# A change to a kernel

A Trainium2 kernel in raw Bass. Each change is traced through the code before it is run; then its result is given, and at the end why.

## The inputs

From the reference program:

~~~python
kernel_name = 'mk_flamingo_gated_d4_seqx_r4_6bbbd5'
~~~

The reference program's inputs, by name, type and shape:

~~~text
x: float32 [8, 256, 256]
ctx_1024: float32 [8, 77, 256]
mask_BxSxS2_bf1: bool [8, 256, 77]
g_xattn: float32 [4]
g_ffn: float32 [4]
L0_xattn_Wq: float32 [256, 256]
L0_xattn_bq: float32 [256]
L0_xattn_Wk: float32 [256, 256]
L0_xattn_bk: float32 [256]
L0_xattn_Wv: float32 [256, 256]
L0_xattn_bv: float32 [256]
L0_xattn_Wo: float32 [256, 256]
L0_xattn_bo: float32 [256]
L0_ffn_router_w: float32 [256, 8]
L0_ffn_router_b: float32 [8]
L0_ffn_sw1: float32 [256, 512]
L0_ffn_sb1: float32 [512]
L0_ffn_sw2: float32 [512, 256]
L0_ffn_sb2: float32 [256]
L0_ffn_rw1: float32 [8, 256, 512]
L0_ffn_rb1: float32 [8, 512]
L0_ffn_rw2: float32 [8, 512, 256]
L0_ffn_rb2: float32 [8, 256]
L1_xattn_Wq: float32 [256, 1024]
L1_xattn_Wkv: float32 [256, 2048]
L1_xattn_Wo: float32 [1024, 256]
L1_xattn_null_kv: float32 [2, 64]
L1_xattn_q_scale: float32 [64]
L1_xattn_k_scale: float32 [64]
L1_xattn_ln_in_g: float32 [256]
L1_xattn_ln_in_b: float32 [256]
L1_xattn_ln_ctx_g: float32 [256]
L1_xattn_ln_ctx_b: float32 [256]
L1_xattn_ln_out_g: float32 [256]
L1_xattn_ln_out_b: float32 [256]
L1_ffn_Wr: float32 [256, 8]
L1_ffn_br: float32 [8]
L1_ffn_W1: float32 [8, 256, 1024]
L1_ffn_b1: float32 [8, 1024]
L1_ffn_W2: float32 [8, 1024, 256]
L1_ffn_b2: float32 [8, 256]
L2_xattn_Wq: float32 [256, 1024]
L2_xattn_bq: float32 [1024]
L2_xattn_Wk: float32 [256, 1024]
L2_xattn_bk: float32 [1024]
L2_xattn_Wv: float32 [256, 1024]
L2_xattn_bv: float32 [1024]
L2_xattn_Wo: float32 [1024, 256]
L2_xattn_bo: float32 [256]
L2_ffn_gate_W: float32 [8, 256]
L2_ffn_gate_b: float32 [8]
L2_ffn_wi_W: float32 [1024, 256]
L2_ffn_wi_b: float32 [1024]
L2_ffn_wo_W: float32 [256, 1024]
L2_ffn_wo_b: float32 [256]
L2_ffn_lora_A: float32 [8, 4, 256]
L2_ffn_lora_B: float32 [8, 1024, 4]
L3_xattn_Wq: float32 [256, 256]
L3_xattn_bq: float32 [256]
L3_xattn_Wk: float32 [256, 256]
L3_xattn_bk: float32 [256]
L3_xattn_Wv: float32 [256, 256]
L3_xattn_bv: float32 [256]
L3_xattn_Wo: float32 [256, 256]
L3_xattn_bo: float32 [256]
L3_ffn_gate_w: float32 [8, 256]
L3_ffn_gate_bias: float32 [8]
L3_ffn_w1: float32 [8, 256, 256]
L3_ffn_w3: float32 [8, 256, 256]
L3_ffn_w2: float32 [8, 256, 256]
L3_ffn_sw1: float32 [512, 256]
L3_ffn_sw3: float32 [512, 256]
L3_ffn_sw2: float32 [256, 512]
~~~

## The kernel

This version passes the check below. Parts that the changes do not touch are left out, as marked.

~~~python
from contextlib import ExitStack
import concourse.bass as bass
import numpy as np
from concourse import mybir
F32 = mybir.dt.float32
F32R = mybir.dt.float32r
U8 = mybir.dt.uint8
I32 = mybir.dt.int32
ACT = mybir.ActivationFunctionType
ALU = mybir.AluOpType
AX = mybir.AxisListType
P = 128
NBATCH = 8
# ... lines 14 to 20 left out
HEADS = 16
GROUP = 4
GROUPS = HEADS // GROUP
# ... lines 24 to 71 left out
def build(nc, dram, out, stages):
    with ExitStack() as whole:
# ... lines 74 to 83 left out
        psum = whole.enter_context(nc.psum_tensor("psum", [P, 8, BANK], F32))
# ... lines 85 to 97 left out
        before, ones = resident("before", [P, P]), resident("ones", [P, P])
# ... lines 99 to 116 left out
        for (_, a), (_, f), following in zip(attentions, expert_layers, [n for kind, n in attentions[1:]] + [None]):
            with ExitStack() as pair:
                front = front_part(env, pair, f)
                with ExitStack() as scope:
                    attention_layer(env, scope, a, front)
                clear_semaphores()
                with ExitStack() as scope:
                    ffn_layer(env, scope, f, following, front)
# ... lines 125 to 178 left out
def rows_part(env, n, sb, xn, depth, bank, stated):
# ... lines 180 to 201 left out
    def power(pool, k, tiles):
# ... lines 203 to 258 left out
    return dict(load=load, load_late=load_late, variance=variance, power=power, normalise=normalise,
# ... lines 260 to 271 left out
def context_part(env, n, sb, work, weights_loaded, rows):
# ... lines 273 to 386 left out
    def gpsimd(pool):
        if own:
            rows["power"](pool, 0, slice(0, TILES))
        if hd == 16:
            rows["power"](pool, 0, slice(0, TILES))
            nc.gpsimd.memset(values[:, :, :, hd:64 - hd], 0.0).then_inc(sems["cleared"], 1)
        for b in range(NBATCH if own else 0):
# ... lines 394 to 396 left out
            if b == 2:
                rows["power"](pool, 1, slice(0, TILES))
# ... lines 399 to 475 left out
    def keys_out(act):
# ... lines 477 to 480 left out
        for j, (w, c, half) in enumerate(k_list):
# ... lines 482 to 490 left out
            elif hd == 16:
                dst, bias = (kT, bk) if w is wk else (kr, bkr)
# ... lines 493 to 640 left out
def front_part(env, pair, n):
# ... lines 642 to 648 left out
    def sb(nm, shape, dt=F32):
        return pair.enter_context(nc.sbuf_tensor(f"{name}_{nm}", shape, dt))
# ... lines 651 to 673 left out
    if row is not None:
# ... lines 675 to 711 left out
    def power(pool, b):
# ... lines 713 to 767 left out
    f.update(load=load, store=store, variance=variance, power=power, normalise=normalise, turn=turn,
             turned_out=turned_out, route=route, logits_out=logits_out, turned_left=sems["staged"],
             logits_left=sems["logits_out"], gate_row=gate_row if row is not None else None, add_row=add_row)
    return f
def ffn_layer(env, scope, n, following, front):
# ... lines 773 to 777 left out
    t = dict(front=front, last=following is None)
    if routed:
        t["xn_all"] = front["xn_all"]
# ... lines 781 to 788 left out
    t["work"] = {"ctxnT": sb("spare", [P, DC * NBATCH * CTX])} if following is not None and own_follows(n) else {}
    r_sync, r_vector = (find_rows if routed else choose_low_rank)(env, scope, n, t)
    e_sync, e_gpsimd, e_tensor, e_scalar, e_vector, credits = (routed_experts if routed else experts)(env, scope, n, t)
    tables = (lambda name, shape, dt=F32: sb(f"c_{name}", shape, dt)) if routed else carve(
        front["xn_ring"][:].rearrange("p r t d -> p (r t d)"))
    if following is not None:
        rows = rows_part(env, following, tables, *t["rows_places"](ATTN[following]), t["stated"])
    ahead = t["ahead"] = None if following is None else context_part(env, following, tables, t["work"], False, rows)
# ... lines 797 to 865 left out
def find_rows(env, scope, n, t):
    cfg = FFN[n]
    nc, dram, psum, tg = env["nc"], env["dram"], env["psum"], env["tg"]
    before, ones, counting, marks, codes = (env[k] for k in ("before", "ones", "counting", "marks", "codes"))
    name, E = cfg["name"], cfg["experts"]
    gate = tg[:, 4 + n:5 + n]
    gates, logits, rb = t["gates"], t["front"]["logits"], t["front"]["rb"]
# ... lines 873 to 923 left out
    def place_rows(dve, step):
# ... lines 925 to 929 left out
        while d < TILES:
            step.did(nc.vector.tensor_copy(other[:, 0:d, :], have[:, 0:d, :]))
            step.then(nc.vector.tensor_tensor(other[:, d:, :], have[:, d:, :], have[:, 0:TILES - d, :], ALU.add))
            have, other, d = other, (behind if have is totals else have), 2 * d
# ... lines 934 to 1012 left out
def choose_low_rank(env, scope, n, t):
# ... lines 1014 to 1019 left out
    choose = Choice(env, n, sb, sems, t["front"]["logits"])
# ... lines 1021 to 1024 left out
    def vector(dve):
# ... lines 1026 to 1029 left out
        nc.vector.tensor_tensor(um[:].rearrange("p t (e r) -> p t e r", r=cfg["lora"]),
                                t["front"]["low_rank"][:].rearrange("p t (e r) -> p t e r", r=cfg["lora"]),
                                choose.oh1[:].unsqueeze(3).to_broadcast(with_r), ALU.mult).then_inc(sems["masked"], 1)
    return sync, vector
def experts(env, scope, n, t):
    cfg = FFN[n]
    nc, dram, psum, x, ident, front = env["nc"], env["dram"], env["psum"], env["x"], env["ident"], t["front"]
    name, U = cfg["name"], cfg["units"]
    HC = UNIT // P
    xT, xh, xl, uh, ul = front["xT"], t["xh"], t["xl"], t["uh"], t["ul"]
# ... lines 1040 to 1043 left out
    w1raw, w2raw = ([front[f"{k}raw{u}"] for u in range(U)] for k in ("w1", "w2"))
# ... lines 1045 to 1048 left out
    hh, hl = sb("hh", [P, 2, HC, CHUNK], F32R), front["hl"]
# ... lines 1050 to 1222 left out
def routed_experts(env, scope, n, t):
# ... lines 1224 to 1232 left out
    FIRST = (NBATCH // 2 + (shared == 1)) if shared else 0
    HEAD = range(0, FIRST)
    TAIL = range(FIRST, NBATCH if shared else 0)
    SUMS_AT = FIRST - 1 if shared == 1 else 5
# ... lines 1237 to 1251 left out
    w1s, w2s, b1s = (t["front"].get(k) for k in ("w1s", "w2s", "b1s"))
    xT_all = t["front"]["xT"]
# ... lines 1254 to 1369 left out
    def gpsimd(pool):
# ... lines 1371 to 1384 left out
        for j in range(2 * TILES):
            if j >= RING:
                pool.wait_ge(sems["combined"], j - RING + 1)
            if rows and j >= 8 and j % 4 == 0:
                rows["power"](pool, j // 4 - 2, batch_tiles(j // 4 - 2))
# ... lines 1390 to 1393 left out
        for b in range(NBATCH - 2 if rows else NBATCH, NBATCH):
            rows["power"](pool, b, batch_tiles(b))
    def tensor(pe):
# ... lines 1397 to 1435 left out
        def shared_blocks(blocks, v0, r0):
            order = [(b, u) for b in blocks for u in range(shared)]
            for j in range(len(order) + 1):
# ... lines 1439 to 1441 left out
                if blocks is HEAD and j == 1:
                    t["count_chosen"](pe)
                if blocks is HEAD and j == SUMS_AT:
# ... lines 1445 to 1676 left out
def attention_layer(env, scope, n, front):
# ... lines 1678 to 1691 left out
    with ExitStack() as part:
        attend(env, part, n, t, front)
def first_rows_and_keys(env, scope, n):
# ... lines 1695 to 1702 left out
    before, ones, counting, marks, codes = (env[k] for k in ("before", "ones", "counting", "marks", "codes"))
# ... lines 1704 to 1710 left out
    with nc.Block() as block:
# ... lines 1712 to 1724 left out
            sp.dma_start(before[:], dram["before"]).then_inc(sems["tables_in"], 16)
# ... lines 1726 to 1730 left out
        def _(pool):
# ... lines 1732 to 1734 left out
            for b in range(NBATCH):
                rows["power"](pool, b, batch_tiles(b))
# ... lines 1737 to 1765 left out
        @block.vector
        def _(dve):
            here["key_scales"](dve)
            for b in range(NBATCH + 1):
                if b < NBATCH:
                    dve.wait_ge(x_in[b], 16)
                    for tile in range(b * TPB, (b + 1) * TPB):
                        nc.vector.bn_stats(env["stats"][:, tile, :], x[:, tile, :]).then_inc(sems["stated"], 1)
                    rows["variance"](dve, b, batch_tiles(b))
                if b >= 1:
                    rows["normalise"](dve, b - 1, b - 1)
            for j in range(NBATCH):
                here["values_out"](dve, j)
            step = Step(dve, sems["chain"])
            dve.wait_ge(sems["iota_out"], 1)
            step.did(nc.vector.tensor_scalar(marks[:], counting[:, 0:MARKS], float(P), None, ALU.mult))
            step.then(nc.vector.tensor_scalar(position[:], counting[:, P:P + 1], 1.0, None, ALU.add))
            step.then(nc.vector.tensor_scalar(codes[:], counting[:, 0:2 * TILES], float(P), position[:], ALU.mult, ALU.add))
            step.then(nc.vector.tensor_scalar(counting[:, 0:P], counting[:, 0:P], -float(P), None, ALU.add))
def attend(env, scope, n, t, front):
    cfg = ATTN[n]
    nc, dram, psum, x, ident, tg = env["nc"], env["dram"], env["psum"], env["x"], env["ident"], env["tg"]
    name, hd, keys, inner, NC = cfg["name"], cfg["hd"], cfg["keys"], t["inner"], t["NC"]
    xT, keysT, values = t["xT"], t["keysT"], t["values"]
    rope, own, mask = cfg["rope"], cfg["l2norm"], cfg["mask"]
    small = hd == 16
    gate = tg[:, n:n + 1]
    HALF = HEADS // 2
    STEPS = 2 * TPB
    GROUPS = NBATCH * STEPS
    CH = NC // 2
    def group(g):
        b, r = divmod(g, STEPS)
        return b, r // TPB, r % TPB
    def sb(nm, shape, dt=F32):
        return scope.enter_context(nc.sbuf_tensor(f"{name}_{nm}_sb", shape, dt))
    wq, wo = t["wq"], sb("wo", [P, NC, D])
    added_row = sb("added_row", [P, D])
    qT = [sb(f"qT{i}", [P, NC, SEQ]) for i in range(2)]
    shifted = None if own else [sb(f"shifted{i}", [P, HALF, keys]) for i in range(2)]
    probs = [sb(f"probs{i}", [P, HALF, keys]) for i in range(2)]
    probsT = [sb(f"probsT{i}", [keys, HALF, SEQ]) for i in range(2)]
    top = [sb(f"top{i}", [P, HALF]) for i in range(2)]
    totals = [sb(f"total{i}", [P, HALF]) for i in range(2)]
    inv = [sb(f"inv{i}", [P, HALF]) for i in range(2)] if small else None
    inv_of = [sb(f"inv_of{i}", [P, TPB, HALF, hd]) for i in range(2)] if small else None
    inv_T = sb("inv_T", [P, SEQ]) if small else None
    attT = sb("attT", [P, NC, SEQ])
    loads = []
    if own:
        q_scale = sb("q_scale", [P, 1])
        of_head = sb("of_head", [P, 2])
        spread = sb("spread", [P, 2, 32])
        q2 = [sb(f"q2{i}", [P, CH, SEQ]) for i in range(2)]
        sq_rows = sb("sq_rows", [P, SEQ])
        qss = sb("qss", [P, TPB, HALF])
        qrn = [sb(f"qrn{i}", [P, TPB, HALF]) for i in range(2)]
        y_all = sb("y_all", [P, TILES, D])
        gain, out_rows = sb("gain", [P, D]), sb("out_rows", [P, 2, D])
        loads += [(out_rows[:], dram[f"{name}_ln_out"].partition_broadcast(P)), (q_scale[:], dram[f"{name}_q_scale"]), (of_head[:], dram["of_head"])]
    else:
        bq, bo = sb("bq", [P, NC]), sb("bo", [P, D])
        loads += [(bq[:], dram[f"{name}_bq"]), (bo[:], dram[f"{name}_bo"].partition_broadcast(P))]
    if rope:
        wqr, bqr = t["wqr"], sb("bqr", [P, NC])
        q_raw, qr = sb("q_raw", [P, NC, SEQ]), sb("qr", [P, NC, SEQ])
        cos, sin = sb("cosq", [P, SEQ]), sb("sinq", [P, SEQ])
        loads += [(bqr[:], dram[f"{name}_bqr"]), (cos[:], dram["cos"]),
                  (sin[:], dram["sin"])]
    if mask == "window":
        window, seen, seen_gate = sb("window", [P, TPB, CTX]), sb("seen", [P, TPB]), sb("seen_gate", [P, TPB])
        loads += [(window[:], dram["window"]), (seen[:], dram["seen"])]
    if mask == "given":
        mask8, mask_cap = sb("mask8", [P, TILES, CTX], U8), sb("mask_cap", [P, TILES, CTX])
        loads += [(mask8[:], dram["mask"])]
    sems = {k: env["sem"](f"{name}l_{k}") for k in (
        "loaded", "made", "q_ready", "q_out", "q_done", "sq_ready", "sq_copied", "sq_turned", "sq_out", "q_inverted",
        "scored", "s_free", "chain", "shift", "exped", "probs", "turned", "pt_out", "multiplied", "att_out",
        "y_ready", "y_out", "inv_spread", "inv_out", "topped", "row_added", "gated_row", "wo_in", "stats", "var_done", "rstd_done", "applied", "gained", "added")}
    NQ = (2 if rope else 1) * max(1, NC // 2)
# ... lines 1846 to 1852 stand in the diff
    def squares_at(s):
        h = (s + 4) // 2
        return h if own and s % 2 == 0 and 0 <= h < 2 * NBATCH else None
    def scores_at(s):
        return s + 2 if 0 <= s + 2 < GROUPS else None
    def norm_at(s):
        return s + 1 if 0 <= s + 1 < GROUPS else None
    def turn_at(s):
        return s if 0 <= s < GROUPS else None
    def values_at(s):
# ... lines 1863 to 1876 stand in the diff
            uses.append(("q", queries_at(s)[0] * NQ + queries_at(s)[1]))
        if squares_at(s) is not None:
            uses += [("square", squares_at(s)), ("square_turned", squares_at(s))]
        if values_at(s) is not None:
            uses += [("values", values_at(s) * AV + m) for m in range(AV)]
        if output_at(s) is not None:
            uses.append(("output", output_at(s)))
        if rows_at(s) is not None:
            uses.append(("rows", rows_at(s)))
        if logits_at(s) is not None:
            uses.append(("logits", logits_at(s)))
    place = {use: k for k, use in enumerate(uses)}
    left_by = {"q": sems["q_out"], "square": sems["sq_copied"], "square_turned": sems["sq_out"], "values": sems["att_out"],
               "output": sems["y_out"], "rows": front["turned_left"], "logits": front["logits_left"]}
    def spare(kind, k):
        return psum[:, 6 + place[kind, k] % 2, :]
    def take_spare(pe, kind, k):
        before = place[kind, k] - 2
        if before >= 0:
            pe.wait_ge(left_by[uses[before][0]], uses[before][1] + 1)
        return spare(kind, k)
    def score_banks(g):
        return psum[:, 2 * (g % 2):2 * (g % 2) + 2, 0:4 * keys].rearrange("p b (h k) -> p b h k", k=keys)
    scores_read = "exped" if own else "s_free" if mask else "shift"
    NB_ = 2
    split = lambda v: v[:].rearrange("p (b h) k -> p b h k", b=NB_)
    wide = [P, NB_, HALF // NB_, keys]
    each = lambda v: v.rearrange("p (b h) -> p b h", b=NB_).unsqueeze(3).to_broadcast(wide)
    with nc.Block() as block:
        @block.sync
        def _(sp):
            for dst, src in loads:
                sp.dma_start(dst, src).then_inc(sems["loaded"], 16)
            sp.dma_start(wo[:], dram[f"{name}_wo"]).then_inc(sems["wo_in"], 16)
            front["load"](sp)
            front["store"](sp)
        @block.tensor
        def _(pe):
            def queries(b, j):
                w = wqr if rope and j >= NQ // 2 else wq
                bank = take_spare(pe, "q", b * NQ + j)
                for s in range(2):
                    c = (2 * j + s) % NC
                    for k in range(DC):
                        last = nc.tensor.matmul(bank[:, s * SEQ:(s + 1) * SEQ], w[:, k, c * P:(c + 1) * P],
                                                xT[:, k, b * SEQ:(b + 1) * SEQ], start=(k == 0), stop=(k == DC - 1))
                last.then_inc(sems["q_ready"], 1)
            def squares(h):
                pe.wait_ge(sems["q_out"], 2 * h + 2)
                if h == 0:
                    pe.wait_ge(sems["made"], 2)
                bank = take_spare(pe, "square", h)
                for c in range(CH):
                    last = nc.tensor.matmul(bank[32 * c:32 * c + 32, 0:SEQ], spread[:, h % 2, :], q2[h % 2][:, c, :],
                                            start=True, stop=True)
                last.then_inc(sems["sq_ready"], 1)
            def turn_squares(h):
                pe.wait_ge(sems["sq_copied"], h + 1)
                bank = take_spare(pe, "square_turned", h)
                for tile in range(TPB):
                    last = nc.tensor.transpose(bank[:, tile * P:(tile + 1) * P], sq_rows[:, tile * P:(tile + 1) * P],
                                               ident[:])
                last.then_inc(sems["sq_turned"], 1)
            def scores(g):
                b, hf, tile = group(g)
                rows = slice(tile * P, (tile + 1) * P)
                if rope:
                    pe.wait_ge(sems["q_done"], b + 1)
                else:
                    pe.wait_ge(sems["q_out"], b * NQ + min(NQ, (hf + 1) * max(1, NQ // 2)))
                if g >= 2:
                    pe.wait_ge(sems[scores_read], g - 1)
                if small:
                    for j in range(2):
                        part = slice(64 * j, 64 * j + 64)
                        last = nc.tensor.matmul(psum[:, 2 * (g % 2) + j, 0:4 * keys], qT[b % 2][part, hf, rows],
                                                keysT[part, hf, b, :, :], start=True, stop=True)
                else:
                    for j in range(CH):
                        c = hf * CH + j
# ... lines 1957 to 1972 left out
            def weigh_values(h, m):
# ... lines 1974 to 1977 left out
                if small:
                    pe.wait_ge(sems["inv_spread"], (h + 1) * TPB)
                bank = take_spare(pe, "values", h * AV + m)
                if small:
# ... lines 1982 to 2009 left out
            for s in range(FIRST, LAST):
                if scores_at(s) is not None:
# ... lines 2012 to 2014 left out
                if turn_at(s) is not None:
                    turn(s, 0)
                if squares_at(s) is not None:
                    squares(squares_at(s))
                if turn_at(s) is not None:
                    turn(s, 1)
                if squares_at(s) is not None:
                    turn_squares(squares_at(s))
                if values_at(s) is not None:
                    for m in range(AV):
                        weigh_values(values_at(s), m)
                if output_at(s) is not None:
                    output(output_at(s))
                if rows_at(s) is not None:
                    front["turn"](pe, rows_at(s), take_spare(pe, "rows", rows_at(s)))
                if logits_at(s) is not None:
                    front["route"](pe, logits_at(s), take_spare(pe, "logits", logits_at(s)))
        @block.scalar
        def _(act):
# ... lines 2034 to 2083 left out
            def values_out(h, m):
                hf = h % 2
                act.wait_ge(sems["multiplied"], h * AV + m + 1)
                if small:
# ... lines 2088 to 2099 left out
            for s in range(FIRST, LAST):
                if queries_at(s):
                    queries_out(*queries_at(s))
                if squares_at(s) is not None:
                    squares_out(squares_at(s))
                if turn_at(s) is not None:
                    turned_out(s)
                if values_at(s) is not None:
                    for m in range(AV):
                        values_out(values_at(s), m)
                if scores_at(s) is not None:
                    exps(scores_at(s))
                if rows_at(s) is not None:
                    front["turned_out"](act, rows_at(s), spare("rows", rows_at(s)))
        def add_row(pool, b):
            where = slice(b * TPB, (b + 1) * TPB)
            if b == 0:
                pool.wait_ge(sems["gated_row"], 1)
            nc.gpsimd.tensor_tensor(x[:, where, :], x[:, where, :],
                                    added_row[:].unsqueeze(1).to_broadcast([P, TPB, D]), ALU.add).then_inc(
                                        sems["row_added"], 1)
        if not small and not own:
            @block.gpsimd
            def _(pool):
                for b in range(NBATCH):
                    add_row(pool, b)
                front["gate_row"](pool)
                for b in range(NBATCH):
                    front["power"](pool, b)
                    front["add_row"](pool, b)
        if small:
            @block.gpsimd
            def _(pool):
                def shift(g):
                    pool.wait_ge(sems["topped"], g + 1)
                    dst = split(shifted[g % 2])
                    nc.gpsimd.tensor_tensor(dst, dst, each(top[g % 2][:]), ALU.subtract).then_inc(sems["shift"], 1)
                if front["gate_row"]:
                    front["gate_row"](pool)
                if mask == "window":
                    shift(0)
                for g in range(GROUPS + 2 * STEPS):
                    if g >= 2 * STEPS - 1 and (g + 1) % STEPS == 0 and g // STEPS - 1 < NBATCH:
                        front["power"](pool, g // STEPS - 1)
                    if front["gate_row"] and g >= 2 * STEPS + 1 and g % STEPS == 1:
                        front["add_row"](pool, g // STEPS - 2)
                    if g >= GROUPS:
                        continue
                    if mask == "window" and g + 1 < GROUPS:
                        shift(g + 1)
                    if g % STEPS == 0:
                        add_row(pool, g // STEPS)
                    h, tile = divmod(g, TPB)
                    pool.wait_ge(sems["probs"], g + 1)
                    if h >= 2 and tile == 0:
                        pool.wait_ge(sems["multiplied"], (h - 1) * AV)
                    nc.gpsimd.tensor_copy(inv_of[h % 2][:, tile, :, :],
                                          inv[g % 2][:].unsqueeze(2).to_broadcast([P, HALF, hd])).then_inc(
                                              sems["inv_spread"], 1)
        if own:
            def add_normed(pool, b):
                tiles = slice(b * TPB, (b + 1) * TPB)
                add_row(pool, b)
                pool.wait_ge(sems["var_done"], b + 1)
                nc.gpsimd.tensor_tensor(env["rstd"][:, tiles], env["var"][:, tiles], env["half"][:, tiles],
                                        ALU.pow).then_inc(sems["rstd_done"], 1)
                pool.wait_ge(sems["applied"], b + 1)
                nc.gpsimd.tensor_tensor(y_all[:, tiles, :], y_all[:, tiles, :],
                                        gain[:].unsqueeze(1).to_broadcast([P, TPB, D]), ALU.mult).then_inc(
                                            sems["gained"], 1)
                pool.wait_ge(sems["gained"], b + 1)
                pool.wait_ge(sems["row_added"], b + 1)
                nc.gpsimd.tensor_tensor(x[:, tiles, :], x[:, tiles, :], y_all[:, tiles, :], ALU.add).then_inc(
                    sems["added"], 1)
            @block.gpsimd
            def _(pool):
                nc.gpsimd.memset(spread[:], 0.0).then_inc(sems["made"], 1)
                pool.wait_ge(sems["loaded"], 16 * len(loads))
                pool.wait_ge(sems["made"], 1)
                for v in range(2):
# ... lines 2180 to 2187 stand in the diff
                    nc.gpsimd.tensor_tensor(qrn[h % 2][:].rearrange("p t h -> p (t h)"), qss[:].rearrange("p t h -> p (t h)"),
# ... lines 2189 to 2198 stand in the diff
            def soft(g):
                b, hf, tile = group(g)
                s4 = score_banks(g)
                mx = top[g % 2]
                dve.wait_ge(sems["scored"], g + 1)
                if g >= 2:
                    dve.wait_ge(sems["exped"], g - 1)
                if own:
                    step.then(nc.vector.tensor_reduce(mx[:].rearrange("p (b h) -> p b h", b=NB_), s4, AX.X, ALU.max))
                    if tile == 0:
                        dve.wait_ge(sems["q_inverted"], b * 2 + hf + 1)
                    nc.vector.scalar_tensor_tensor(mx[:], mx[:], -1.0, qrn[hf][:, tile, :], ALU.mult, ALU.mult).then_inc(
                        sems["shift"], 1)
                    return
                dst, source = split(shifted[g % 2]), s4
                if mask:
                    if mask == "given":
                        row, op = mask_cap[:, b * TPB + tile, :], ALU.max
                    else:
                        row, op = window[:, tile, :], ALU.subtract
                    source = dst
                    nc.vector.tensor_tensor(dst, s4, row.unsqueeze(1).unsqueeze(1).to_broadcast(wide), op).then_inc(
                        sems["s_free"], 1)
                    dve.wait_ge(sems["s_free"], g + 1)
                if mask == "window":
                    nc.vector.tensor_reduce(mx[:].rearrange("p (b h) -> p b h", b=NB_), source, AX.X,
                                            ALU.min).then_inc(sems["topped"], 1)
                    return
                step.then(nc.vector.tensor_reduce(mx[:].rearrange("p (b h) -> p b h", b=NB_), source, AX.X, ALU.min))
                nc.vector.tensor_tensor(dst, source, each(mx[:]), ALU.subtract).then_inc(sems["shift"], 1)
            def norm(g):
                b, hf, tile = group(g)
                h = b * 2 + hf
                p, total = probs[g % 2], totals[g % 2]
                dve.wait_ge(sems["exped"], g + 1)
                step.then(nc.vector.tensor_reduce(total[:], p[:], AX.X, ALU.add))
                if small:
                    if g >= 2:
                        dve.wait_ge(sems["inv_spread"], g - 1)
                    nc.vector.reciprocal(inv[g % 2][:], total[:]).then_inc(sems["probs"], 1)
                else:
                    step.then(nc.vector.reciprocal(total[:], total[:]))
                    nc.vector.tensor_tensor(p[:], p[:], total[:].unsqueeze(2).to_broadcast([P, HALF, keys]),
                                            ALU.mult).then_inc(sems["probs"], 1)
            def values_out(h):
                dve.wait_ge(sems["inv_out"], h + 1)
                if h >= 2 and h % 2 == 0:
                    dve.wait_ge(sems["y_ready"], h // 2)
                nc.vector.tensor_tensor(attT[:, h % 2, :], spare("values", h)[:, 0:SEQ], inv_T[:], ALU.mult).then_inc(
                    sems["att_out"], 1)
            def add_output(b):
                dve.wait_ge(sems["y_ready"], b + 1)
                if not own:
                    dve.wait_ge(sems["row_added"], b + 1)
                y = spare("output", b).rearrange("p (t d) -> p t d", d=D)
                where = slice(b * TPB, (b + 1) * TPB)
                if own:
                    nc.vector.tensor_scalar(y_all[:, where, :], y, 1.0, None, ALU.mult)
                    for tile in range(TPB):
                        last = nc.vector.bn_stats(env["stats"][:, b * TPB + tile, :], y[:, tile, :])
                    last.then_inc(sems["y_out"], 1)
                    dve.wait_ge(sems["y_out"], b + 1)
                    for tile in range(b * TPB, (b + 1) * TPB):
                        last = nc.vector.bn_aggr(env["mv"][:, tile, :], env["stats"][:, tile, :])
                    step.then(last)
                    nc.vector.tensor_scalar(env["var"][:, where], env["mv"][:, where, 1], EPS, None,
                                            ALU.add).then_inc(sems["var_done"], 1)
                    return
                elif mask == "window":
                    for tile in range(TPB):
                        last = nc.vector.scalar_tensor_tensor(x[:, b * TPB + tile, :], y[:, tile, :],
                                                              seen_gate[:, tile:tile + 1], x[:, b * TPB + tile, :],
                                                              ALU.mult, ALU.add)
                else:
                    last = nc.vector.scalar_tensor_tensor(x[:, where, :], y, gate, x[:, where, :], ALU.mult, ALU.add)
                last.then_inc(sems["y_out"], 1)
            def apply_norm(b):
                dve.wait_ge(sems["rstd_done"], b + 1)
                for tile in range(b * TPB, (b + 1) * TPB):
                    last = nc.vector.tensor_scalar(y_all[:, tile, :], y_all[:, tile, :], env["mv"][:, tile, 0:1],
                                                   env["rstd"][:, tile:tile + 1], ALU.subtract, ALU.mult)
                last.then_inc(sems["applied"], 1)
            def turn_positions(b):
                table = lambda v: v[:].unsqueeze(1).to_broadcast([P, NC, SEQ])
                dve.wait_ge(sems["q_out"], b * NQ + NQ)
                step.did(nc.vector.tensor_tensor(q_raw[:], q_raw[:], table(cos), ALU.mult))
                step.then(nc.vector.tensor_tensor(qr[:], qr[:], table(sin), ALU.mult))
                if b >= 2:
                    dve.wait_ge(sems["scored"], (b - 1) * STEPS)
                nc.vector.tensor_tensor(qT[b % 2][:], q_raw[:], qr[:], ALU.add).then_inc(sems["q_done"], 1)
            def sum_squares(h):
                dve.wait_ge(sems["sq_turned"], h + 1)
                if h >= 1:
                    dve.wait_ge(sems["q_inverted"], h)
                turned = spare("square_turned", h)[:, 0:TPB * P].rearrange("p (t j r) -> p t j r", t=TPB, r=32)
                first = 2 * (h % 2)
                nc.vector.tensor_scalar(qss[:].rearrange("p t (r j) -> p t j r", r=2), turned[:, :, :, first:first + 2],
                                        1e-24, None, ALU.max).then_inc(sems["sq_out"], 1)
            dve.wait_ge(sems["loaded"], 16 * len(loads))
            if mask == "window":
                step.then(nc.vector.tensor_scalar(seen_gate[:], seen[:], gate, None, ALU.mult))
            if mask == "given":
                step.then(nc.vector.tensor_scalar(mask_cap[:], mask8[:], -HUGE, -L2_FILL, ALU.mult, ALU.add))
            if own:
                step.then(nc.vector.tensor_scalar(gain[:], out_rows[:, 0, :], gate, None, ALU.mult))
            nc.vector.tensor_scalar(added_row[:], out_rows[:, 1, :] if own else bo[:], gate, None, ALU.mult).then_inc(
                sems["gated_row"], 1)
            for s in range(FIRST, LAST + 1):
                if output_at(s - 1) is not None:
                    add_output(output_at(s - 1))
                if scores_at(s) is not None:
                    soft(scores_at(s))
                if norm_at(s) is not None:
# ... lines 2312 to 2319 stand in the diff
                    front["normalise"](dve, normed_at(s))
                if logits_out_at(s) is not None:
                    front["logits_out"](dve, logits_out_at(s), spare("logits", logits_out_at(s)))
                if values_at(s) is not None and small:
                    values_out(values_at(s))
                if squares_at(s) is not None:
                    sum_squares(squares_at(s))
                if rope and queries_at(s) and queries_at(s)[1] == NQ - 1:
                    turn_positions(queries_at(s)[0])
def _chunks(w):
    r, c = w.shape
    return np.ascontiguousarray(w.reshape(r // P, P, c).transpose(1, 0, 2))
def _units(w1, w2, b1=None):
    out = [np.stack([_chunks(w) for w in w1]), np.stack([_chunks(w) for w in w2])]
    if b1 is not None:
        out.append(np.ascontiguousarray(np.stack([b.reshape(UNIT // P, P).T for b in b1], axis=1)))
    return out
def layout(inputs):
    a = {k: np.asarray(v) for k, v in inputs.items()}
    out = {"x": a["x"], "g_xattn": a["g_xattn"], "g_ffn": a["g_ffn"]}
    ctx = a["ctx_1024"]
    out["ctxT"] = _chunks(np.ascontiguousarray(ctx.reshape(-1, D).T))
    out["ctx"] = np.ascontiguousarray(ctx.transpose(1, 0, 2))
    out["mask"] = np.ascontiguousarray(
        a["mask_BxSxS2_bf1"].view(np.uint8).reshape(TILES, P, CTX).transpose(1, 0, 2))
    out["ident"] = np.eye(P, dtype=np.float32)
    out["rank"] = np.ascontiguousarray(np.broadcast_to((8 - np.arange(8)).astype(np.float32), (P, TILES, 8)))
    w1 = [*a["L0_ffn_rw1"], a["L0_ffn_sw1"]]
    w2 = [*a["L0_ffn_rw2"], a["L0_ffn_sw2"]]
    out["f0_w1"], out["f0_w2"], out["f0_b1"] = _units(w1, w2, [*a["L0_ffn_rb1"], a["L0_ffn_sb1"]])
    out["f0_b2"] = np.concatenate([a["L0_ffn_rb2"], a["L0_ffn_sb2"][None]])
    out["f0_wr"], out["f0_rb"] = _chunks(a["L0_ffn_router_w"]), a["L0_ffn_router_b"]
    halves = [slice(0, UNIT), slice(UNIT, 2 * UNIT)]
    out["f1_w1"], out["f1_w2"], out["f1_b1"] = _units(
        [w[:, h] for w in a["L1_ffn_W1"] for h in halves], [w[h] for w in a["L1_ffn_W2"] for h in halves],
        [b[h] for b in a["L1_ffn_b1"] for h in halves])
    out["f1_b2"], out["f1_wr"], out["f1_rb"] = a["L1_ffn_b2"], _chunks(a["L1_ffn_Wr"]), a["L1_ffn_br"]
    wi, wo = a["L2_ffn_wi_W"].T, a["L2_ffn_wo_W"].T
    out["f2_w1"], out["f2_w2"], out["f2_b1"] = _units(
        [wi[:, h] for h in halves], [wo[h] for h in halves], [a["L2_ffn_wi_b"][h] for h in halves])
    out["f2_b2"], out["f2_rb"] = a["L2_ffn_wo_b"][None], a["L2_ffn_gate_b"]
    out["f2_wr"] = _chunks(np.concatenate([a["L2_ffn_gate_W"], a["L2_ffn_lora_A"].reshape(-1, D)]).T)
    lb = a["L2_ffn_lora_B"].transpose(0, 2, 1).reshape(32, 2, UNIT)
    out["f2_lb"] = np.ascontiguousarray(lb)
    w1 = [np.concatenate([p, q]).T for p, q in zip(a["L3_ffn_w1"], a["L3_ffn_w3"])]
    w2 = [w.T for w in a["L3_ffn_w2"]]
    for h in (slice(0, D), slice(D, 2 * D)):
        w1.append(np.concatenate([a["L3_ffn_sw1"][h], a["L3_ffn_sw3"][h]]).T)
        w2.append(a["L3_ffn_sw2"][:, h].T)
    out["f3_w1"], out["f3_w2"] = _units(w1, w2)
    out["f3_wr"], out["f3_rb"] = _chunks(a["L3_ffn_gate_w"].T), a["L3_ffn_gate_bias"]
    for n in range(4):
        c, pre = ATTN[n], f"L{n}_xattn_"
        w = {k: a[pre + k] for k in ("Wq", "Wk", "Wv", "Wo") if pre + k in a}
        if n == 1:
            w["Wk"], w["Wv"] = a[pre + "Wkv"][:, :HEADS * c["hd"]], a[pre + "Wkv"][:, HEADS * c["hd"]:]
        if n in (0, 3):
            w = {k: v.T for k, v in w.items()}
        for k, v in w.items():
            out[f"a{n}_w{k[1]}"] = _chunks(v)
        if n != 1:
            for k in ("bq", "bk"):
                out[f"a{n}_{k}"] = np.ascontiguousarray(a[pre + k].reshape(-1, P).T)
            out[f"a{n}_bv"], out[f"a{n}_bo"] = a[pre + "bv"], a[pre + "bo"]
    per_feature = lambda g, b: np.ascontiguousarray(np.stack([g, b]).reshape(2, DC, P).transpose(2, 0, 1))
    out["a1_ln_in"] = per_feature(a["L1_xattn_ln_in_g"], a["L1_xattn_ln_in_b"])
    out["a1_ln_ctx"] = per_feature(a["L1_xattn_ln_ctx_g"], a["L1_xattn_ln_ctx_b"])
    out["a1_ln_out"] = np.stack([a["L1_xattn_ln_out_g"], a["L1_xattn_ln_out_b"]])
    out["a1_k_scale"] = np.ascontiguousarray(np.tile(a["L1_xattn_k_scale"], 2)[:, None])
    out["a1_q_scale"] = np.ascontiguousarray(np.tile(a["L1_xattn_q_scale"], 2)[:, None])
    null = a["L1_xattn_null_kv"]
    out["a1_null"] = np.ascontiguousarray(np.broadcast_to(null[0], (1, 1, HEADS, 64)))
    out["a1_null_v"] = np.ascontiguousarray(np.broadcast_to(null[1], (1, NBATCH, HEADS, 64)))
    partner = (np.arange(D) // 16) * 16 + (np.arange(D) + 8) % 16
    for k in "qk":
        out[f"a3_w{k}r"] = _chunks(a[f"L3_xattn_W{k}"][partner].T)
        out[f"a3_b{k}r"] = np.ascontiguousarray(a[f"L3_xattn_b{k}"][partner].reshape(-1, P).T)
    k = np.arange(P)
    out["before"] = (k[:, None] < k[None, :]).astype(np.float32)
    out["ones"] = np.ones((P, P), np.float32)
# ... lines 2400 to 2417 left out
def kernel(**inputs):
# ... lines 2419 to 2422 left out
    for name, v in layout(inputs).items():
        arrays[f"in_{name}"] = v
        dram[name] = nc.dram_tensor(f"in_{name}", v.shape, mybir.dt.from_np(v.dtype), kind="ExternalInput").ap()
# ... lines 2426 to 2428 left out
~~~

## The check

Each version is built for the chip and then run in the instruction-level simulator with its race detector on. The run must end, and the outputs must be finite and agree with the reference within bounds. A version can fail by a data race, a semaphore race, a deadlock, NaN or inf, wrong values, a read of memory that it has not written, or a refusal by the build. The simulator fills memory that was never written with NaN and refuses most reads of bytes that still belong to an earlier tile.

## Change 1, to the kernel above

~~~diff
--- before.py
+++ after.py
@@ -1846,7 +1846,8 @@
     Q_AHEAD = 6 if own else 4
     AV = 1 if small else CH // 2
     LAG = 3 if own else 0
-    FIRST, LAST = -Q_AHEAD, GROUPS + 6 + LAG
+    BEHIND = GROUPS + 3 + LAG
+    FIRST, LAST = -Q_AHEAD, GROUPS + 6 + LAG + (0 if small else NBATCH + 1)
     def queries_at(s):
         b, j = divmod(s + Q_AHEAD, STEPS)
         return (b, j) if b < NBATCH and j < NQ else None
@@ -1863,14 +1864,21 @@
         return s // 2 - 1 if s % 2 == 0 and 0 <= s // 2 - 1 < 2 * NBATCH else None
     def output_at(s):
         return (s - 5) // STEPS if s >= 5 and (s - 5) % STEPS == 0 and (s - 5) // STEPS < NBATCH else None
+    def front_at(s, steps):
+        if small:
+            return output_at(s - steps)
+        b = s - steps - BEHIND
+        return b if 0 <= b < NBATCH else None
+    def varied_at(s):
+        return front_at(s, 1)
     def normed_at(s):
-        return output_at(s - 2 - LAG)
+        return front_at(s, 2)
     def rows_at(s):
-        return output_at(s - 3 - LAG)
+        return front_at(s, 3)
     def logits_at(s):
-        return output_at(s - 4 - LAG)
+        return front_at(s, 4)
     def logits_out_at(s):
-        return output_at(s - 5 - LAG)
+        return front_at(s, 5)
     uses = []
     for s in range(FIRST, LAST):
         if queries_at(s):
@@ -2180,8 +2188,6 @@
                     last = nc.gpsimd.tensor_copy(spread[:, v, 2 * v:2 * v + 2], of_head[:])
                 last.then_inc(sems["made"], 1)
                 for h in range(2 * NBATCH):
-                    if h >= 7 and h % 2 == 1:
-                        front["power"](pool, (h - 7) // 2)
                     pool.wait_ge(sems["sq_out"], h + 1)
                     if h >= 2:
                         pool.wait_ge(sems["exped"], (h - 1) * TPB)
@@ -2189,10 +2195,10 @@
                                             env["half32"][:, 0:TPB * HALF], ALU.pow).then_inc(sems["q_inverted"], 1)
                     if h >= 5 and h % 2 == 1:
                         add_normed(pool, (h - 5) // 2)
-                for b in range(NBATCH - 3, NBATCH):
+                for b in range(NBATCH - 2, NBATCH):
+                    add_normed(pool, b)
+                for b in range(NBATCH):
                     front["power"](pool, b)
-                    if b + 1 < NBATCH:
-                        add_normed(pool, b + 1)
         @block.vector
         def _(dve):
             step = Step(dve, sems["chain"])
@@ -2312,8 +2318,8 @@
                     norm(norm_at(s))
                 if own and output_at(s - 2) is not None:
                     apply_norm(output_at(s - 2))
-                if output_at(s - 1 - LAG) is not None:
-                    b = output_at(s - 1 - LAG)
+                if varied_at(s) is not None:
+                    b = varied_at(s)
                     dve.wait_ge(sems["added" if own else "y_out"], b + 1)
                     front["variance"](dve, b)
                 if normed_at(s) is not None:
~~~

### Trace

1. The diff, hunk by hunk.
 - Hunk 1 adds `BEHIND = GROUPS + 3 + LAG` and extends `LAST` by `NBATCH + 1` when not `small`. It touches the step loops of PE, ACT and DVE.
 - Hunk 2 adds `front_at` and `varied_at`, and reroutes `normed_at`, `rows_at`, `logits_at` and `logits_out_at`. It changes the order in `uses`, hence banks 6 and 7 through `place`.
 - Hunk 3 removes the in-loop `front["power"]` from the `own` pool stream.
 - Hunk 4 rewrites the pool tail: `add_normed` for the last two batches, then `power` for all eight.
 - Hunk 5 makes the DVE variance call use `varied_at(s)`. The `added`/`y_out` wait is kept.

2. Constants. A query bank holds two slices of `SEQ`, and `turn_squares` writes `TPB` tiles of P into one bank. TPB = 2 is taken here, since the defining line is left out. Then STEPS = 4, GROUPS = 32, and LAG is 3 for `own`, else 0. The results below hold for any TPB wherever they are symbolic.

3. Does the small path move? `front_at(s, k)` becomes `output_at(s - k)`, and the old forms were `output_at(s - k - LAG)`. These agree when LAG = 0, which is every layer that is not `own`. A layer both `small` and `own` would get two gpsimd bodies. The l2norm layer is layer 1, whose scales are tiled twice to fill 128 rows, so its hd is 64. `LAST` is unchanged for small. This path is identical.

4. Does the extended loop reach every batch on a non-small layer? With L = LAG, the steps for batch b are: variance at 36+L+b, normalise at 37+L+b, rows at 38+L+b, logits at 39+L+b, logits_out at 40+L+b.
 - For b = 7 the last two are 46+L and 47+L. `LAST` is 32+6+L+9 = 47+L.
 - PE and ACT run `range(FIRST, LAST)`, so 46+L is in. DVE runs to `LAST + 1`, so 47+L is in.
 - `uses` is built over `range(FIRST, LAST)` and holds logits 7.
 Exact, with no slack and no loss.

5. Do the extra steps re-trigger older work? `output_at` is capped by `< NBATCH`, the values by `< 2 * NBATCH`, scores and norm by `< GROUPS`, queries by `b < NBATCH`. All return None past the tail.

6. Is the variance of batch b behind its data? `output_at` gives b = 7 at s = 33, so `add_output(7)` runs on DVE at s = 34 and `apply_norm(7)` at s = 35. Variance 0 comes at s = 36 (or 39 for `own`). The wait `dve.wait_ge(sems["added" if own else "y_out"], b + 1)` remains. For `own`, `added` is incremented only by the pool, after waits on `gained` and `row_added`. That covers both pool writes of `x`.

7. Shared scratch for `own`: `env["stats"]`, `env["mv"]`, `env["var"]` and `env["rstd"]` serve both the output norm and the front norm of the same tiles. Could variance b overwrite `mv` while `apply_norm(b)` reads it? `added` b+1 follows `gained`, which follows `pool.wait_ge(sems["applied"], b + 1)`, which is incremented by the last reader of `mv` and `rstd`. The pool's read of `var` completes before `rstd_done`, which DVE has waited on. The power for batch b comes later still. Ordered by semaphores, not just by queue.

8. Pool order for `own`. The h loop runs 0 to 15, and `add_normed` is called at h = 5, 7, ..., 15 for b = 0..5. The tail calls 6 and 7, then `power` 0..7: eight of each.
 - Can it cycle? `add_normed(7)` needs `var_done` 8 (DVE s = 34) and `applied` 8 (DVE s = 35). Both precede DVE's first front wait at s = 39.
 - DVE variance 0 waits for `added` 1, already earned.
 - Normalise 0 at s = 40 needs power 0, which the pool reaches after `added` 8. Power 0 needs variance 0, issued at s = 39.
 No cycle. For a middle trip, normalise 4 at s = 44 needs power 4, fed by variance 4 at s = 43.
 - The removed powers sat before `sq_out` waits. Those waits and `exped` stay, and `q_inverted` is only reached sooner.

9. The other non-small layer's pool stream runs all `add_row`, then `gate_row`, then `power` and `front["add_row"]` per batch. `add_output` needs `row_added` only, so nothing there waits on an earlier front step. Batch b's `front["add_row"]` follows power b; if it waits on normalise b, then DVE reaches normalise b needing, of the pool's work, only power b. No cycle.

10. Banks 6 and 7 in the main phase, now without rows and logits between. An `own` period reads q; then at even s q, square, square_turned, two values (taking AV = 2); then q and output at s = 9. At s = 10, square waits on output 1: `y_out` 2, from `add_output` heading DVE step 10. DVE's step 9 items need scores that PE issued by step 9. This closes. In the tail, values 14 at s = 30 waits on output 6, left by the head of DVE step 30, also after finished scores.

11. Banks in the new tail. The order is rows0, rows1, logits0, rows2, logits1, ..., rows7, logits6, logits7.
 - rows0 waits on the last values use, rows1 on output 7 (`y_out` 8), logits0 on rows0 (`staged` 1).
 - rows k waits on rows k-1, drained by ACT in its previous step.
 - logits k waits on logits k-1: PE at step 39+L+k, DVE draining at step 39+L+k. Before that drain, DVE's same step does normalise k+2 and variance k+3.
 - logits7 has place two after logits6's predecessor: with rows7, logits6, logits7 the wait is on rows7, `staged` 8. logits6 waits on logits5. So logits6 and logits7 sit in different banks, and `spare` uses the same `place` for writer and reader.
 PE and an evacuating engine never meet in one bank unordered. The Trainium skill's PSUM page makes that meeting a collision error, and `take_spare` excludes it.

12. Reuse of the normalised rows. Formerly `logits_out(b-1)` preceded normalise b on DVE (s = 6+4b against 7+4b), so every earlier turn was implied finished. Now only logits_out b-4 precedes normalise b. Does `normalise` rely on that? Its body is left out. `t["xn_all"] = front["xn_all"]` shows that routed layers keep all rows, while `xn_ring` is carved when not routed. Layers 0 and 1 supply per-expert `rw1` or `W1` weights; the low-rank ring layer appears to be layer 2. Its attention is masked or windowed, and a window needs `shift` on the pool, which exists only under `small`. If it is windowed, the ring probably lies on the unmoved path. If `normalise` does wait on a ring slot of turn b-1, PE's turn b-1 (step 37+L+b) follows logits b-3, which needs logits_out b-4, already done on DVE. No deadlock even then.

13. Variance b+1 now precedes normalise b. They touch different tiles by `b`, and any internal counts are in left-out lines. Nothing printed ties them together.

14. Weighing. Step counts are exact, all eight batches run on each engine, no cycle was found, and the shared statistics are ordered by `added`. The riskiest access is variance overwriting `mv` after `apply_norm`, closed by `pool.wait_ge(sems["applied"], b + 1)` ahead of `added`. The remaining risk is hidden ring or staging waits in `front_part`. The forecast is a pass.

Verdict before the run: it passes the check (chance of passing: 85 in 100).

### Result

The version passed the check. It also gave the right result on a Trainium2 chip.

## Why change 1 passed

A near version read memory that it had not written, or went out of bounds:

~~~text
RuntimeError: Attempt to read data for sbuf tensor f1_logits (id: 207) accessed memory that's potentially conflicting with
  - f0_logits (line 650, 
~~~

From that version to this one:

~~~diff
--- before.py
+++ after.py
@@ -1848,5 +1848,5 @@
     LAG = 3 if own else 0
     BEHIND = GROUPS + 3 + LAG
-    FIRST, LAST = -Q_AHEAD, GROUPS + 6 + LAG + (0 if small else NBATCH)
+    FIRST, LAST = -Q_AHEAD, GROUPS + 6 + LAG + (0 if small else NBATCH + 1)
     def queries_at(s):
         b, j = divmod(s + Q_AHEAD, STEPS)
~~~

The code's own loop bounds decide this case. `front_at` gives batch b at `s = b + steps + BEHIND`. For a layer that is not small, logits 7 therefore falls on PE step `GROUPS + LAG + 14`, and logits_out 7 on DVE step `GROUPS + LAG + 15`. PE runs `range(FIRST, LAST)` and DVE runs `range(FIRST, LAST + 1)`. With `NBATCH + 1`, `LAST` is `GROUPS + LAG + 15`, so both steps are the last ones that run. There is no slack.

The near version's `NBATCH` makes `LAST` one smaller. PE then ends after logits 6 and DVE after logits_out 6, while rows 7 still runs. `uses` is built over the same range, so it drops logits 7 too, and no wait in the printed loops is left unmet. The run ended in a refused read, not a deadlock: the last batch's part of `f1_logits` is simply never written.

The message reports a read of `f1_logits` over bytes that still belong to `f0_logits`. That fits a buffer allocated per pair at an address which the previous pair released. The message does not name the reader; it is likely the expert choice in the `ffn_layer` that follows.

The body of the front norm's `variance` is left out. If it reuses the output norm's statistics on the `own` layer, the wait on `added` in `dve.wait_ge(sems["added" if own else "y_out"], b + 1)` keeps the two apart.

The trace in hindsight. Step 4 decided it: it counted logits 7 at 46+L and logits_out 7 at 47+L against `LAST` of 47+L, "Exact, with no slack and no loss". The near version confirms it: with `LAST` one smaller, logits 7 is lost.



Step 2 assumed TPB = 2, but the count holds symbolically. Steps 7, 9 and 13 rested on left-out `variance`, `power` and `add_row` bodies. Step 12 guessed that "the ring probably lies on the unmoved path"; `normalise` is left out. The pass settles these doubts for this version in the simulator, and the separate chip run gave the right result. The ring is on a moved path: `L2_xattn_Wq` is [256, 1024] with `HEADS = 16`, so layer 2, the low-rank ring layer, has hd 64 and is not `small`.

To carry over. When a software-pipelined loop's stages move to later steps, compute the last batch's step for each engine against that engine's own range end. If the wait table is built over the same range and no other engine waits for the dropped stage, a loop that is too short drops the work silently instead of hanging.
